# A change to a kernel

A Trainium2 kernel in raw Bass. Each change is traced through the code before it is run; then its result is given, and at the end why.

## The inputs

From the reference program:

~~~python
kernel_name = 'mk_prb_d1_jaxref_r8_c63ea5'
~~~

The reference program's inputs, by name, type and shape:

~~~text
L0_attn_x: float32 [4, 1024, 128]
L0_attn_W_attn: float32 [128, 384]
L0_attn_b_attn: float32 [384]
L0_attn_W_proj: float32 [128, 128]
L0_attn_b_proj: float32 [128]
L0_attn_score_gain: float32 []
L0_ffn_gate_w: float32 [128, 8]
L0_ffn_gate_b: float32 [8]
L0_ffn_w1: float32 [8, 128, 256]
L0_ffn_b1: float32 [8, 256]
L0_ffn_w2: float32 [8, 128, 256]
L0_ffn_b2: float32 [8, 256]
L0_ffn_wg: float32 [8, 256, 256]
L0_ffn_bg: float32 [8, 256]
L0_ffn_w3: float32 [8, 256, 128]
L0_ffn_b3: float32 [8, 128]
~~~

## The kernel

This version passes the check below. Parts that the changes do not touch are left out, as marked.

~~~python
from contextlib import ExitStack
import concourse.bass as bass
from concourse import mybir
F32 = mybir.dt.float32
BF16 = mybir.dt.bfloat16
I32 = mybir.dt.int32
ALU = mybir.AluOpType
ACT = mybir.ActivationFunctionType
AX = mybir.AxisListType.X
P = 128
LN_EPS = 1e-5
SMALL = 1e-6
HUGE = 1e30
HALF = 512
TERMS_Q = (0, 0, 1, 1, 0, 2)
TERMS_K = (0, 1, 0, 1, 2, 0)
VW = 10
SUM_R, SUM_U = 8, 9
def wait(engine, semaphore, value):
    if isinstance(value, int) and value <= 0:
        return
    engine.wait_ge(semaphore, value)
def layer_kernel(nc, x, w_attn, b_attn, w_proj, b_proj, score_gain, gate_w, gate_b,
                 w1, b1, w2, b2, wg, bg, w3, b3, out):
    B, T, C = x.shape
    E, _, F = w1.shape
    H = 16
    D = C // H
    N = B * T
    NT = N // P
    TB = T // P
    assert C == P and D == 8 and F == 2 * P
    TOPK = 2
    NX = -(-(N * TOPK + E * (P - 1)) // P)
    NX += -NX % 4
    NQ = B * H // 4
    CH = T // HALF
    STEPS = [(c, j) for c in range(CH) for j in range(TB) if P * j < HALF * (c + 1)]
    NS = len(STEPS)
    NH = 2 * NS
    LOW = [max(0, P * j - HALF * c) for c, j in STEPS]
    DIAG = [P * j >= HALF * c for c, j in STEPS]
    ND = 2 * sum(DIAG)
    masks_to = lambda y: y // NH * ND + sum(DIAG[z // 2] for z in range(y % NH + 1))
    PIECES, MCOLS = [], TB - 1
# ... lines 46 to 61 left out
    NP = len(PIECES)
    ENDS = [max(k for k in range(NS) if STEPS[k][0] == c) for c in range(CH)]
    LAST = [2 * max(k for k in range(NS) if STEPS[k][0] == c) + 1 for c in range(CH)]
    PLAN = ["V", "VA", "V", "V", "V", "VA", "V", "VA", "V", "A", "V", "", "A", "", "V", "",
            "V", "VA", "V", "VA", "V", "VA", "V", "VA"]
    PIECE_OF = [(h, e) for h in range(NH) for e in PLAN[h]]
    assert len(PIECE_OF) == NP
    R_POOL = {1, 3, 5, 7, 8, 10, 12, 14, 17, 19, 21, 23}
    RLAG, AVLAG = 2, 5
    NU, NW = 8, 8
    NSLOT, NPB = 5, 2
    QUAD_SLOTS = -(-4 * NS // NSLOT) * NSLOT
    slot_of = lambda n: n % (4 * NS) % NSLOT
    def slot_free(n):
        q, k = divmod(n, 4 * NS)
        v = q * QUAD_SLOTS + k - NSLOT
        return v // QUAD_SLOTS * 4 * NS + min(v % QUAD_SLOTS + 1, 4 * NS)
    def pieces_done(m, engine):
        q, k = divmod(m, NP)
        return q * sum(e == engine for _, e in PIECE_OF) + sum(e == engine for _, e in PIECE_OF[:k + 1])
    MID = NQ // 2 - 1
    def by_pool(i, y):
        at = i if y >= 0 or not isinstance(i, int) else i - 1
        if isinstance(at, int) and (at == MID or at == 0 and y % (2 * NH) < 2 * NH - RLAG):
            return False
        return y % NH in R_POOL
    ROUTE_M, ROUTE_PLACES, ROUTE_STEPS = 13, 30, 33
    ctx = ExitStack()
    with ctx:
        def sb(name, shape, dt=F32):
            return ctx.enter_context(nc.sbuf_tensor(name, shape, dt))
        def sem(name):
            return ctx.enter_context(nc.semaphore(name))
        def dram(name, shape, dt=F32):
            return nc.dram_tensor(name, shape, dt, kind="Internal").ap()
# ... lines 97 to 102 left out
        ident = sb("ident", [P, P])
        tri = sb("earlier", [P, P])
        ones = sb("ones", [P, P])
        causal = sb("causal", [P, P])
# ... lines 107 to 110 left out
        wa = sb("wa", [P, 3 * C])
        wgate = sb("wgate", [P, E])
# ... lines 113 to 115 left out
        bv = sb("bv", [1, C])
# ... lines 117 to 120 left out
        xn = sb("xn", [P, NT, C])
        logit = sb("logit", [P, NT, E])
# ... lines 123 to 126 left out
        msum = sb("msum", [P, NQ, 4, MCOLS])
        weights = ExitStack()
        w12, wgs, w3s, b12, bgs, b3s = [weights.enter_context(nc.sbuf_tensor(name, shape, F32)) for name, shape in (
            ("w12", [P, E, 2 * F]), ("wgs", [P, E, 2, F]), ("w3s", [P, E, 2, C]),
            ("b12", [P, E, 2 * F]), ("bgs", [P, E, F]), ("b3s", [P, E, C]))]
        weights.close()
        xr = sb("xr", [P, NT, C])
        gat = sb("gat", [P, 2, NT, C])
        sb("rest_of_weights", [P, E * (7 * F + 3 * C) - 3 * NT * C])
        bank = [ctx.enter_context(nc.psum_tensor(f"bank{i}", [P, 2, HALF], F32)) for i in range(4)]
        c_pool, c_vec = sem("constants_pool"), sem("constants_vec")
        w_in, w_ffn = sem("small_weights_in"), sem("ffn_weights_in")
        x_in, w_late = sem("x_in"), sem("late_weights_in")
        s_gain = sem("gain_sign")
        ln_v, ln_s = sem("ln_vector"), sem("ln_sqrt")
        xnb_ready, tr_done, xnT_ready = sem("xnb_ready"), sem("xn_transposed"), sem("xnT_ready")
        q_mm, k_mm, v_mm, g_mm = sem("q_mm"), sem("k_mm"), sem("v_mm"), sem("gate_mm")
        qk_f = sem("qk_float_ready")
        v_ev, lg_ev, k_mean, m_mm = sem("v_evacuated"), sem("logits_evacuated"), sem("k_mean"), sem("k_mean_mm")
        part_a, part_v = sem("part_rounded"), sem("part_rest")
        part_out, v_out = sem("parts_stored"), sem("v_stored")
        route, r_mm, r_exp = sem("route"), sem("route_mm"), sem("route_exp")
        z_out, xs_out = sem("xs_zeroed"), sem("xs_scattered")
        qk_in = [sem("quad_in0"), sem("quad_in1")]
        s_ready, u_ready, w_done, w_mask = sem("scores_ready"), sem("u_ready"), sem("w_done"), sem("w_masked")
        r_ready = [sem(f"r_ready{i}") for i in range(NW)]
        r_used, u_used = sem("r_used"), sem("u_used")
# ... lines 154 to 161 left out
        fin_in, fin_v, ms_t, rec_out = sem("final_in"), sem("final_vec"), sem("ms_transposed"), sem("rec_stored")
        y_in, yn_ready, proj = [sem("y_in0"), sem("y_in1")], sem("yn_ready"), sem("proj")
        gathered, res_half, res_out = sem("gathered"), sem("result_half"), sem("result_out")
        phase = ExitStack()
        def tmp(name, shape, dt=F32):
            return phase.enter_context(nc.sbuf_tensor(name, shape, dt))
        x_t = tmp("x_t", [P, NT, C])
        st = tmp("st", [P, NT, 6])
        mv = tmp("mv", [P, NT, 2])
        lnw = tmp("lnw", [P, 5, NT])
        xnb = tmp("xnb", [P, TB, C])
        xnT = tmp("xnT", [P, T])
        qkf = tmp("qkf", [P, 2, B, T])
        ksum = tmp("ksum", [P, 2])
        rest = tmp("rest", [P, 2, T])
        parts = tmp("parts", [P, 2, 3, T], BF16)
        vb = tmp("vb", [P, 4, TB, 4, VW])
        rt = [tmp(f"rt{i}", [P, NT, E]) for i in range(6)]
        rs = tmp("rs", [P, 12, NT])
        rx = tmp("rx", [P, NX + 4, E])
# ... lines 182 to 185 left out
        QS = [tmp(f"QS{i}", [P, 2, T], BF16) for i in range(2)]
        KS = [tmp(f"KS{i}", [P, 4, T], BF16) for i in range(2)]
        VS = [tmp(f"VS{i}", [P, TB, 4, VW]) for i in range(2)]
        yq = [tmp(f"yq{i}", [P, CH, HALF]) for i in range(2)]
        junk = [tmp(f"junk{i}", [P, HALF], BF16) for i in range(NPB)]
        OPERANDS = 2 * (T + 2 * T + TB * 4 * VW + T) + NPB * HALF // 2
        U = [tmp(f"U{i}", [P, 2, HALF]) for i in range(NU)]
        W = [tmp(f"W{i}", [P, 2, HALF]) for i in range(NW)]
        phase.close()
        phase.enter_context(nc.sbuf_tensor("operands_of_B", [P, OPERANDS], F32))
        xt = [tmp(f"xt{i}", [P, C]) for i in range(2)]
        xT = [tmp(f"xT{i}", [P, C]) for i in range(2)]
        xb = [tmp(f"xb{i}", [P, 2 * F]) for i in range(2)]
        zb = [tmp(f"zb{i}", [P, F]) for i in range(2)]
        zT = [tmp(f"zT{i}", [P, 2, P]) for i in range(2)]
        gb = [tmp(f"gb{i}", [P, F]) for i in range(2)]
        sg = [tmp(f"sg{i}", [P, F]) for i in range(2)]
# ... lines 203 to 213 left out
        flat = [bk[:, :, :].rearrange("p a n -> p (a n)") for bk in bank]
# ... lines 215 to 217 left out
        def rows_of(ap, n):
            return ap.to_broadcast([P, n])
        score = lambda n: bank[slot_of(n) // 2][:, slot_of(n) % 2, :]
        piece = lambda m: bank[2 + m % NPB][:, 1, :]
        def wait_pieces(engine):
            for e in "VA":
                engine.wait_ge(p_used[e], pieces_done(NP * NQ - 1, e))
        def experts(engine, t):
            at = 4 * (t - 1) if not isinstance(t, int) or t else 0
            return nc.values_load_multi_w_load_instructions(
                te[0:1, at:at + 8] if isinstance(at, int) else te[0:1, bass.ds(at, 8)], engines=[engine],
                min_val=0, max_val=E - 1, skip_runtime_bounds_check_because="te is a minimum with E - 1")[1]
        block = ctx.enter_context(nc.Block())
        @block.sync
        def _(sp):
# ... lines 233 to 250 left out
            def load_quad(q, par):
                for r in range(2):
                    for k in range(len(TERMS_Q)):
                        rows = slice(64 * r + D * k, 64 * r + D * (k + 1))
                        sp.dma_start(QS[par][rows, :, :], qk_q[0, q, r, TERMS_Q[k]]).then_inc(qk_in[par], 16)
                        sp.dma_start(KS[par][rows, r::2, :], qk_q[1, q, r, TERMS_K[k]]).then_inc(qk_in[par], 16)
                sp.dma_start(VS[par][:, :, :, :].rearrange("p t g n -> p t (g n)"), v_d[q]).then_inc(qk_in[par], 16)
            def store_quad(q, i, par):
                sp.wait_ge(acc_ev, (q + 1) * CH)
                for g in range(4):
                    sp.dma_start(acc_q[q, g], yq[par][32 * g:32 * g + VW, :, :].rearrange("p c n -> p (c n)"),
                                 ).then_inc(y_out[par], 16)
            sp.wait_ge(part_out, 16 * 2 * B + 1)
            sp.wait_ge(v_out, 16 * 4 * B + 1)
            sp.wait_ge(route, ROUTE_STEPS)
            sp.wait_ge(c_vec, 8)
# ... lines 267 to 271 left out
                sp.dma_start(wgs[:, e, :, :], wg[e].rearrange("(k p) n -> p k n", p=P)).then_inc(w_ffn, 16)
                sp.dma_start(w3s[:, e, :, :], w3[e].rearrange("(k p) n -> p k n", p=P)).then_inc(w_ffn, 16)
                sp.dma_start(b12[:, e, 0:F], rows_of(b1[e:e + 1], F)).then_inc(w_ffn, 16)
                sp.dma_start(b12[:, e, F:2 * F], rows_of(b2[e:e + 1], F)).then_inc(w_ffn, 16)
                sp.dma_start(bgs[:, e, :], rows_of(bg[e:e + 1], F)).then_inc(w_ffn, 16)
                sp.dma_start(b3s[:, e, :], rows_of(b3[e:e + 1], C)).then_inc(w_ffn, 16)
            with sp.Fori(0, NQ // 2 - 1) as i:
                for par in range(2):
                    store_quad(i * 2 + par, i, par)
                    sp.wait_ge(u_used, (i * 2 + (par + 1)) * NH)
                    load_quad(i * 2 + (par + 2), par)
            sp.wait_ge(xs_out, 16 * 2 * NT)
            sp.wait_ge(u_used, MID * 2 * NH)
            xs_t = xs_d.rearrange("(k p) c -> k p c", p=P)
            def ffn_sp(i, par):
                wait(sp, f["tx"], i - 1)
                sp.dma_start(xt[par][:, :], xs_t[i]).then_inc(fx[par], 16)
            for i in range(2):
                ffn_sp(i, i)
            with sp.Fori(1, NX // 2) as t:
                for par in range(2):
                    ffn_sp(t * 2 + par, par)
            for par in range(2):
                sp.wait_ge(fy[par], 16 * NX // 2)
            sp.dma_start(xr[:, :, :], x_v).then_inc(fin_in, 16)
            for par in range(2):
                store_quad(NQ - 2 + par, NQ // 2 - 1, par)
            for par in range(2):
                sp.wait_ge(y_out[par], 16 * 4 * NQ // 2)
            wait_pieces(sp)
            sp.dma_start(sums[:, 0, :], acc_d[:, SUM_R, :]).then_inc(fin_in, 16)
# ... lines 303 to 320 left out
        def _(pool):
            pool.memset(ident[:, :], 0.0).then_inc(c_pool, 1)
            pool.memset(tri[:, :], 0.0).then_inc(c_pool, 1)
            pool.memset(ones[:, :], 1.0).then_inc(c_pool, 1)
            pool.wait_ge(c_pool, 3)
            pool.affine_select(out=ident[:, :], in_=ident[:, :], compare_op=ALU.not_equal, fill=1.0, base=0,
                               pattern=[[-1, P]], channel_multiplier=1).then_inc(c_pool, 1)
# ... lines 328 to 331 left out
            pool.iota(iota8[:, :], [[1, E]], base=-E, channel_multiplier=0,
                      allow_small_or_imprecise_dtypes=True).then_inc(c_pool, 1)
            pool.iota(iota_t[:, :], [[P, NT]], base=0, channel_multiplier=0,
                      allow_small_or_imprecise_dtypes=True).then_inc(c_pool, 1)
            pool.iota(iota_x[:, :], [[1, NX + 4]], base=-1, channel_multiplier=0,
                      allow_small_or_imprecise_dtypes=True).then_inc(c_pool, 1)
            pool.wait_ge(c_pool, 9)
            with pool.Fori(0, B) as b:
                for n in range(2):
                    for s in range(2):
                        pool.wait_ge(part_a, b * 6 + (2 * n + s + 1))
                        pool.tensor_tensor(gate_p[:, 2 * n + s:2 * n + s + 1], usel[:, 0:1], usel[:, 0:1], ALU.mult)
                        full = rest[:, s, :] if n else qkf[:, s, bass.ds(b, 1), :].rearrange("p a t -> p (a t)")
                        pool.tensor_tensor(rest[:, s, :], full, parts[:, s, n, :], ALU.subtract).then_inc(part_v, 1)
            places = [(k, t) for t in range(NT) for k in range(TOPK)]
            def scatter(x):
                if x == 0:
                    pool.wait_ge(z_out, 16 * 4)
                    pool.wait_ge(route, ROUTE_STEPS)
                for k, t in places[x * len(places) // (2 * NH):(x + 1) * len(places) // (2 * NH)]:
                    pool.indirect_dma_start(xs_d, bass.IndirectOffsetOnAxis(pos[:, k, t:t + 1], 0),
                                            xn[:, t, :], None).then_inc(xs_out, 16)
            def gather(x):
                if x == 0:
                    for par in range(2):
                        pool.wait_ge(fy[par], 16 * NX // 2)
                for k, t in places[x * len(places) // (2 * NH):(x + 1) * len(places) // (2 * NH)]:
                    pool.indirect_dma_start(gat[:, k, t, :], None, ys_d,
                                            bass.IndirectOffsetOnAxis(pos[:, k, t:t + 1], 0)).then_inc(gathered, 16)
            def attention_pool(i, first, drain, move=None):
                for x in range(2 * NH):
                    if move:
                        move(x)
                    if not drain and DIAG[x % NH // 2]:
                        pool.wait_ge(w_done, i * (4 * NH) + 2 * (x + 1))
                        pool.tensor_tensor(W[x % NW][:, :, 0:P], W[x % NW][:, :, 0:P],
                                           causal[:, :].unsqueeze(1).to_broadcast([P, 2, P]),
                                           ALU.mult).then_inc(w_mask, 1)
                    y = x - 1
                    if (y < 0 and first) or (y >= 0 and drain) or not by_pool(i, y):
                        continue
                    w = HALF - LOW[y % NH // 2]
                    if DIAG[y % NH // 2]:
                        pool.wait_ge(w_mask, i * (2 * ND) + masks_to(y))
                    else:
                        pool.wait_ge(w_done, i * (4 * NH) + 2 * (y + 1))
                    pool.tensor_tensor(W[y % NW][:, :, 0:w], W[y % NW][:, :, 0:w], W[y % NW][:, :, 0:w],
                                       ALU.mult).then_inc(r_ready[y % NW], 1)
            attention_pool(0, True, False, scatter)
            with pool.Fori(1, MID) as i:
# ... lines 382 to 386 left out
        def _(act):
            act.dma_start(wa[:, :], w_attn).then_inc(w_in, 16)
            act.dma_start(gain[:, :], rows_of(score_gain, 1)).then_inc(w_in, 16)
            act.dma_start(bq[:, :], b_attn[0:C].rearrange("(p a) -> p a", a=1)).then_inc(w_in, 16)
            act.dma_start(bv[:, :], row(b_attn[2 * C:3 * C])).then_inc(w_in, 16)
            act.dma_start(wgate[:, :], gate_w).then_inc(w_in, 16)
            act.dma_start(bgate[:, :], rows_of(row(gate_b), E)).then_inc(w_late, 16)
            act.dma_start(wp[:, :], w_proj).then_inc(w_late, 16)
            act.dma_start(bp[:, :], rows_of(row(b_proj), C)).then_inc(w_late, 16)
            act.wait_ge(ln_v, 2 * B + 1)
            act.activation(lnw[:, 1, :], lnw[:, 0, :], ACT.Sqrt).then_inc(ln_s, 1)
            act.wait_ge(w_in, 16 * 5)
            act.activation(gsign[:, 0:1], gain[:, :], ACT.Sign).then_inc(s_gain, 1)
            act.activation(gsign[:, 1:2], gain[:, :], ACT.Abs).then_inc(s_gain, 1)
            act.wait_ge(s_gain, 1)
            act.activation(bq_s[:, :], bq[:, :], ACT.Copy, scale=gsign[:, 0:1]).then_inc(s_gain, 1)
            act.wait_ge(s_gain, 3)
            with act.Fori(0, B) as b:
                act.wait_ge(ln_v, b + (2 * B + 8))
                act.copy(xnb[:, :, :], xn[:, bass.ts(b, TB), :]).then_inc(xnb_ready, 1)
                act.wait_ge(tr_done, b + 1)
                act.activation(xnT[:, :], flat[0], ACT.Identity, accum_out=ksum[:, 0:1]).then_inc(xnT_ready, 1)
                act.wait_ge(m_mm, b + 1)
                act.activation(ksum[:, 1:2], bank[0][:, 1, 0:1], ACT.Copy, scale=-1.0 / T).then_inc(k_mean, 1)
                act.wait_ge(k_mm, b + 1)
                act.wait_ge(k_mean, b + 1)
                act.activation(qkf[:, 1, bass.ds(b, 1), :].rearrange("p a t -> p (a t)"), flat[2], ACT.Identity,
                               bias=ksum[:, 1:2]).then_inc(qk_f, 1)
                act.wait_ge(q_mm, b + 1)
                act.activation(qkf[:, 0, bass.ds(b, 1), :].rearrange("p a t -> p (a t)"), flat[1], ACT.Identity,
                               scale=gsign[:, 0:1], bias=bq_s[:, 0:1]).then_inc(qk_f, 1)
                act.wait_ge(g_mm, b + 1)
                act.copy(logit[:, bass.ts(b, TB), :].rearrange("p t e -> p (t e)"),
                         bank[3][:, 1, 0:TB * E]).then_inc(lg_ev, 1)
                act.wait_ge(v_mm, b + 1)
                act.wait_ge(v_out, b * 64 + 1)
                for half, b_v in enumerate((bank[3], bank[0])):
                    for hq in range(4):
                        heads = b_v[:, 0, :].rearrange("p (t q g d) -> p q t g d", q=4, g=4, d=D)[:, hq]
                        last = act.copy(vb[:, hq, half * TB // 2:(half + 1) * TB // 2, :, 0:D], heads)
                last.then_inc(v_ev, 1)
            with act.Fori(0, B) as b:
                act.wait_ge(part_out, b * 32 + 1)
                for n in range(3):
                    for s in range(2):
                        if n:
                            act.wait_ge(part_v, b * 4 + (2 * n - 1 + s))
                        full = rest[:, s, :] if n else qkf[:, s, bass.ds(b, 1), :].rearrange("p a t -> p (a t)")
                        act.copy(parts[:, s, n, :], full).then_inc(part_a, 1)
            act.wait_ge(route, ROUTE_PLACES)
            act.activation(rs[:, 5, :], rs[:, 4, :], ACT.Exp).then_inc(r_exp, 1)
            def attention_act(i, first, drain):
                for x in range(2 * NH):
                    par, h = divmod(x, NH)
                    if not drain:
                        w = HALF - LOW[h // 2]
                        wait(act, u_used, i * (2 * NH) + (x - NU + 1))
                        for r in range(2):
                            act.wait_ge(s_ready, i * (4 * NH) + (2 * x + r + 1))
# ... lines 446 to 472 left out
            def msum_at(q, g, col):
                return msum[:, q, g, col:col + 1] if isinstance(q, int) else msum[:, bass.ds(q, 1), g, col]
# ... lines 475 to 479 left out
            def ffn_act(i, par, lo, hi):
# ... lines 481 to 496 left out
                if lo >= 4 and hi > -4:
                    act.wait_ge(f["ts"], i - 3)
                    wait(act, f["my"], i - 5)
                    act.copy(sT[par][:, :, :].rearrange("p a n -> p (a n)"), bank[2][:, 0, 0:F]).then_inc(f["cs"], 1)
            for i in range(8):
                ffn_act(i, i % 2, i, 1)
# ... lines 503 to 509 left out
            attention_act(MID, True, False)
            attention_act(MID + 1, False, True)
        @block.tensor
        def _(pe):
            pe.wait_ge(c_pool, 9)
            pe.wait_ge(w_in, 16 * 5)
            with pe.Fori(0, B) as b:
                pe.wait_ge(xnb_ready, b + 1)
                for t in range(TB):
                    last = pe.transpose(flat[0][:, t * P:(t + 1) * P], xnb[:, t, :], ident[:, :])
                last.then_inc(tr_done, 1)
                pe.wait_ge(xnT_ready, b + 1)
                pe.matmul(bank[0][:, 1, 0:1], wa[:, C:2 * C], ksum[:, 0:1],
                          start=True, stop=True).then_inc(m_mm, 1)
                for s, done in ((1, k_mm), (0, q_mm)):
                    for c in range(CH):
                        last = pe.matmul(bank[1 + s][:, c, :], wa[:, s * C:(s + 1) * C],
                                         xnT[:, c * HALF:(c + 1) * HALF], start=True, stop=True)
                    last.then_inc(done, 1)
                for t in range(TB):
                    last = pe.matmul(bank[3][:, 1, t * E:(t + 1) * E], xnT[:, t * P:(t + 1) * P], wgate[:, :],
                                     start=True, stop=True)
                last.then_inc(g_mm, 1)
                for t in range(TB):
                    to = bank[0 if t >= TB // 2 else 3][:, 0, t * P % HALF:t * P % HALF + P]
                    pe.matmul(to, xnT[:, t * P:(t + 1) * P], wa[:, 2 * C:3 * C], start=True, stop=False)
                    last = pe.matmul(to, ones[0:1, :], bv[:, :], start=False, stop=True)
                last.then_inc(v_mm, 1)
            pe.wait_ge(v_ev, B)
            pe.wait_ge(route, ROUTE_M)
            m_all = rt[4][:, :, :].rearrange("p t e -> p (t e)")
            pe.matmul(bank[3][:, 0, 0:NT * E], tri[:, :], m_all, start=True, stop=True).then_inc(r_mm, 1)
            pe.matmul(bank[3][:, 1, 0:NT * E], ones[:, :], m_all, start=True, stop=True).then_inc(r_mm, 1)
            def attention_pe(i, first, drain):
                for x in range(2 * NH):
                    par, h = divmod(x, NH)
                    if not drain:
                        c, j = STEPS[h // 2]
                        lo, p = LOW[h // 2], h % 2
                        if h == 0:
                            pe.wait_ge(qk_in[par], (i + 1) * (16 * 25))
                        for r in range(2):
                            wait(pe, w_done, i * (4 * NH) + slot_free(2 * x + r))
                            pe.matmul(score(2 * x + r)[:, 0:HALF - lo], KS[par][:, 2 * p + r, P * j:P * (j + 1)],
                                      QS[par][:, p, HALF * c + lo:HALF * (c + 1)], start=True, stop=True).then_inc(s_ready, 1)
                    for m, (at_h, e) in enumerate(PIECE_OF):
                        if not drain and at_h == h:
                            before = PIECE_OF[m - NPB][1]
                            wait(pe, p_used[before], i * pieces_done(2 * NP - 1, before)
                                 + pieces_done(par * NP + m - NPB, before))
                            at = 0
                            for g, n, k, w, _ in PIECES[m]:
                                last = pe.matmul(piece(m)[:, at:at + w], QS[par][:, g // 2, P * n:P * (n + 1)],
                                                 KS[par][:, g, k:k + w], start=True, stop=True)
                                at += w
                            last.then_inc(p_ready, 1)
                    y, z = x - AVLAG, x - AVLAG - 1
                    has_r = not ((y < 0 and first) or (y >= 0 and drain))
                    has_u = not ((z < 0 and first) or (z >= 0 and drain))
                    if has_r:
                        pe.wait_ge(r_ready[y % NW], i * (2 * NH // NW) + (y // NW + 1))
                    if has_u and z % NH not in LAST:
                        average(z, U[z % NU], True).then_inc(u_used, 1)
                    if has_r:
                        if STEPS[y % NH // 2][1] == 0 and y % 2 == 0:
                            wait(pe, acc_ev, i * (2 * CH) + (y // NH * CH + STEPS[y % NH // 2][0]))
                        average(y, W[y % NW], False).then_inc(r_used, 1)
                        if y % NH in LAST:
                            average(y, U[y % NU], True).then_inc(u_used, 1)
            def average(y, src, of_u):
                c, j = STEPS[y % NH // 2]
                lo = LOW[y % NH // 2]
                for r in range(2):
                    g = y % 2 * 2 + r
                    last = pe.matmul(bank[3][32 * g:32 * g + VW, 0, lo:HALF],
                                     usel[:, :] if of_u else VS[y // NH % 2][:, j, g, :], src[:, r, 0:HALF - lo],
                                     start=(j == 0 and not of_u), stop=(y % NH // 2 in ENDS and of_u),
                                     skip_group_check=True)
                return last
            pe.wait_ge(route, ROUTE_STEPS)
            attention_pe(0, True, False)
            with pe.Fori(1, MID) as i:
                attention_pe(i, False, False)
            attention_pe(MID, False, True)
            for e in "VA":
                pe.wait_ge(p_used[e], MID * pieces_done(2 * NP - 1, e))
            pe.wait_ge(w_done, MID * 4 * NH)
            pe.wait_ge(w_ffn, 16 * 8 * E)
            def ffn_pe(i, t, par, lo, hi, expert):
                o = 1 - par
                if hi > 0:
                    pe.wait_ge(fx[par], (t + 1) * 16)
                    wait(pe, f["cx"], i)
                    pe.transpose(bank[0][:, 0, 0:P], xt[par][:, :], ident[:, :]).then_inc(f["tx"], 1)
                if lo >= 1 and hi > -1:
                    e = expert(1)
# ... lines 606 to 671 left out
        def _(vec):
            vec.memset(usel[:, :], 0.0).then_inc(c_vec, 1)
            vec.memset(msum[:, :, :, :], 0.0).then_inc(c_vec, 1)
            vec.memset(vb[:, :, :, :, :], 0.0).then_inc(c_vec, 1)
            vec.wait_ge(c_vec, 3)
            vec.memset(usel[:, SUM_U:SUM_U + 1], 1.0).then_inc(c_vec, 1)
            vec.memset(vb[:, :, :, :, SUM_R], 1.0).then_inc(v_out, 1)
            vec.memset(gate_v[:, :], 0.0).then_inc(part_out, 1)
            with vec.Fori(0, B) as b:
                tile = lambda t: bass.ds(b * TB + t, 1)
                vec.wait_ge(x_in, b * 16 + 16)
                for t in range(TB):
                    last = vec.bn_stats(st[:, tile(t), :].rearrange("p a c -> p (a c)"),
                                        x_t[:, tile(t), :].rearrange("p a c -> p (a c)"))
                last.then_inc(ln_v, 1)
                vec.wait_ge(ln_v, b * 2 + 1)
                vec.memset(gate_v[:, :], 0.0)
                for t in range(TB):
                    last = vec.bn_aggr(mv[:, tile(t), :].rearrange("p a c -> p (a c)"),
                                       st[:, tile(t), :].rearrange("p a c -> p (a c)"))
                last.then_inc(ln_v, 1)
            vec.wait_ge(ln_v, 2 * B)
            vec.tensor_scalar(lnw[:, 0, :], mv[:, :, 1], LN_EPS, None, ALU.add).then_inc(ln_v, 1)
            vec.wait_ge(ln_s, 1)
            vec.reciprocal(lnw[:, 2, :], lnw[:, 1, :]).then_inc(ln_v, 1)
            vec.wait_ge(ln_v, 2 * B + 2)
            vec.tensor_tensor(lnw[:, 3, :], lnw[:, 0, :], lnw[:, 2, :], ALU.mult).then_inc(ln_v, 1)
            vec.wait_ge(ln_v, 2 * B + 3)
            vec.tensor_tensor(lnw[:, 4, :], lnw[:, 3, :], lnw[:, 1, :], ALU.add).then_inc(ln_v, 1)
# ... lines 701 to 715 left out
            def chain(*instructions):
                steps[0] += 1
                instructions[-1].then_inc(route, 1)
                vec.wait_ge(route, steps[0])
# ... lines 720 to 767 left out
                  vec.tensor_scalar(te[:, :], rxs[:, :], float(E - 1), None, ALU.min))
            chain(*[vec.tensor_tensor(to, rt[3][:, :, :], chosen[:, :, :], ALU.mult)
                    for to, chosen in ((rt[0][:, :, :], rt[2]), (rt[1][:, :, :], rt[5]))])
            chain(*[vec.tensor_reduce(rs[:, 7 + k, :], rt[k][:, :, :], AX, ALU.add) for k in range(TOPK)])
            chain(vec.tensor_copy(pos[:, :, :], rs[:, 7:9, :]))
            assert steps[0] == ROUTE_PLACES, steps
            vec.wait_ge(r_exp, 1)
            chain(vec.tensor_scalar(rs[:, 6, :], rs[:, 5, :], 1.0, None, ALU.add))
            chain(vec.reciprocal(prob[:, :, 0], rs[:, 6, :]))
            chain(vec.tensor_tensor(prob[:, :, 1], rs[:, 5, :], prob[:, :, 0], ALU.mult))
            assert steps[0] == ROUTE_STEPS, steps
            def attention_vec(i):
                for x in range(2 * NH):
                    par, h = divmod(x, NH)
                    for m, (at_h, e) in enumerate(PIECE_OF):
                        if at_h == h and e == "V":
                            q = i * 2 + par
                            vec.wait_ge(p_ready, q * NP + (m + 1))
                            at = 0
                            for g, n, k, w, col in PIECES[m]:
                                to = msum[:, q, g, col:col + 1] if isinstance(q, int) else msum[:, bass.ds(q, 1), g, col]
                                last = vec.tensor_scalar(junk[m % NPB][:, at:at + w], piece(m)[:, at:at + w], 0.0, None,
                                                         ALU.max, ALU.add, accum_out=to)
                                at += w
                            last.then_inc(p_used["V"], 1)
                    w = HALF - LOW[h // 2]
                    wait(vec, r_used, i * (2 * NH) + (x - NW + 1))
                    for r in range(2):
                        vec.wait_ge(u_ready, i * (4 * NH) + (2 * x + r + 1))
                        vec.scalar_tensor_tensor(W[x % NW][:, r, 0:w], score(2 * x + r)[:, 0:w], 0.0,
                                                 U[x % NU][:, r, 0:w], ALU.max, ALU.mult).then_inc(w_done, 1)
            vec.wait_ge(part_out, 16 * 2 * B + 1)
            vec.wait_ge(v_out, 16 * 4 * B + 1)
            for par in range(2):
                vec.memset(QS[par][:, :, :], 0.0).then_inc(c_vec, 1)
                vec.memset(KS[par][:, :, :], 0.0).then_inc(c_vec, 1)
            attention_vec(0)
            with vec.Fori(1, MID) as i:
                attention_vec(i)
            vec.wait_ge(w_ffn, 16 * 8 * E)
            def ffn_vec(i, t, par, lo, hi, expert):
                o = 1 - par
                if lo >= 1 and hi > -1:
                    e = expert(1)
                    vec.wait_ge(f["mx"], i)
                    vec.tensor_tensor(xb[o][:, :], bank[0][:, 1, :], b12[:, bass.ds(e, 1), :].rearrange("p a n -> p (a n)"),
                                      ALU.add).then_inc(f["bx"], 1)
                    vec.wait_ge(f["bx"], i)
                    wait(vec, f["tz"], i - 2)
                    vec.tensor_tensor(zb[o][:, :], xb[o][:, 0:F], xb[o][:, F:2 * F], ALU.mult).then_inc(f["z"], 1)
                if lo >= 3 and hi > -3:
                    e = expert(3)
                    vec.wait_ge(f["mg"], i - 2)
                    wait(vec, f["sl"], i - 4)
                    vec.tensor_tensor(gb[o][:, :], bank[1][:, 1, 0:F], bgs[:, bass.ds(e, 1), :].rearrange("p a n -> p (a n)"),
                                      ALU.add).then_inc(f["bg"], 1)
                if lo >= 5:
                    e = expert(5)
                    vec.wait_ge(f["my"], i - 4)
                    wait(vec, fy[o], (t + (par - 7) // 2 + 1) * 16)
                    vec.tensor_tensor(yb[o][:, :], bank[2][:, 1, 0:C], b3s[:, bass.ds(e, 1), :].rearrange("p a n -> p (a n)"),
                                      ALU.add).then_inc(f["by"], 1)
# ... lines 830 to 835 left out
                    ffn_vec(t * 4 + k, t * 2 + k // 2, k % 2, 9, 1, lambda back: es[k - back + 5])
            es = experts(mybir.EngineType.DVE, NX // 4)
            for i in range(NX, NX + 5):
                ffn_vec(i, i // 2, i % 2, 9, NX - i, lambda back: es[min(i - NX - back + 5, 7)])
            for par in range(2):
                vec.wait_ge(fy[par], 16 * NX // 2)
            attention_vec(MID)
            vec.wait_ge(s_gain, 2)
            vec.reciprocal(gsign[:, 2:3], gsign[:, 1:2]).then_inc(s_gain, 1)
            wait_pieces(vec)
            by_n = msum[:, :, :, :].rearrange("p q g n -> p n (q g)")
            cut = MCOLS - (TB - 1)
            vec.memset(mrow[:, TB - 1, :], 0.0)
# ... lines 849 to 852 left out
            n64 = B * H
            vec.tensor_tensor(fw[:, 1, :], sums[:, 1, :], flat[3][0:n64, :], ALU.add).then_inc(fin_v, 1)
            vec.wait_ge(fin_v, 1)
            vec.tensor_scalar(fw[:, 2, :], fw[:, 1, :], 2.0 / T, SMALL, ALU.mult, ALU.add).then_inc(fin_v, 1)
            vec.wait_ge(fin_v, 2)
            vec.wait_ge(s_gain, 4)
            vec.tensor_scalar(fw[:, 1, :], fw[:, 2, :], gsign[0:n64, 2:3], None, ALU.mult).then_inc(fin_v, 1)
            vec.wait_ge(fin_v, 3)
            vec.tensor_tensor(fw[:, 2, :], fw[:, 1, :], fw[:, 1, :], ALU.mult).then_inc(fin_v, 1)
# ... lines 862 to 884 left out
_INS = ["L0_attn_x", "L0_attn_W_attn", "L0_attn_b_attn", "L0_attn_W_proj", "L0_attn_b_proj", "L0_attn_score_gain",
        "L0_ffn_gate_w", "L0_ffn_gate_b", "L0_ffn_w1", "L0_ffn_b1", "L0_ffn_w2", "L0_ffn_b2", "L0_ffn_wg",
        "L0_ffn_bg", "L0_ffn_w3", "L0_ffn_b3"]
def kernel(**inputs):
# ... lines 889 to 893 left out
    for name in _INS:
# ... lines 895 to 898 left out
        args.append(nc.dram_tensor("in_" + name, a.shape, mybir.dt.from_np(a.dtype), kind="ExternalInput").ap())
    shape = np.asarray(inputs["L0_attn_x"]).shape
    args.append(nc.dram_tensor("out", shape, F32, kind="ExternalOutput").ap())
# ... lines 902 to 905 left out
~~~

## The check

Each version is built for the chip and then run in the instruction-level simulator with its race detector on. The run must end, and the outputs must be finite and agree with the reference within bounds. A version can fail by a data race, a semaphore race, a deadlock, NaN or inf, wrong values, a read of memory that it has not written, or a refusal by the build. The simulator fills memory that was never written with NaN and refuses most reads of bytes that still belong to an earlier tile.

## Change 1, to the kernel above

~~~diff
--- before.py
+++ after.py
@@ -130,9 +130,15 @@
             ("w12", [P, E, 2 * F]), ("wgs", [P, E, 2, F]), ("w3s", [P, E, 2, C]),
             ("b12", [P, E, 2 * F]), ("bgs", [P, E, F]), ("b3s", [P, E, C]))]
         weights.close()
+        x_t, xnT_all = [weights.enter_context(nc.sbuf_tensor(name, shape, F32)) for name, shape in (
+            ("x_t", [P, NT, C]), ("xnT_all", [P, B, T]))]
+        xnb = [weights.enter_context(nc.sbuf_tensor(f"xnb{i}", [P, TB, C], F32)) for i in range(2)]
+        xnT = [weights.enter_context(nc.sbuf_tensor(f"xnT{i}", [P, T], F32)) for i in range(2)]
+        weights.close()
         xr = sb("xr", [P, NT, C])
         gat = sb("gat", [P, 2, NT, C])
         sb("rest_of_weights", [P, E * (7 * F + 3 * C) - 3 * NT * C])
+        xt = [sb(f"xt{i}", [P, C]) for i in range(2)]
         bank = [ctx.enter_context(nc.psum_tensor(f"bank{i}", [P, 2, HALF], F32)) for i in range(4)]
         c_pool, c_vec = sem("constants_pool"), sem("constants_vec")
         w_in, w_ffn = sem("small_weights_in"), sem("ffn_weights_in")
@@ -140,6 +146,7 @@
         s_gain = sem("gain_sign")
         ln_v, ln_s = sem("ln_vector"), sem("ln_sqrt")
         xnb_ready, tr_done, xnT_ready = sem("xnb_ready"), sem("xn_transposed"), sem("xnT_ready")
+        xnT_kept = sem("xnT_kept")
         q_mm, k_mm, v_mm, g_mm = sem("q_mm"), sem("k_mm"), sem("v_mm"), sem("gate_mm")
         qk_f = sem("qk_float_ready")
         v_ev, lg_ev, k_mean, m_mm = sem("v_evacuated"), sem("logits_evacuated"), sem("k_mean"), sem("k_mean_mm")
@@ -165,14 +172,12 @@
         phase = ExitStack()
         def tmp(name, shape, dt=F32):
             return phase.enter_context(nc.sbuf_tensor(name, shape, dt))
-        x_t = tmp("x_t", [P, NT, C])
         st = tmp("st", [P, NT, 6])
         mv = tmp("mv", [P, NT, 2])
         lnw = tmp("lnw", [P, 5, NT])
-        xnb = tmp("xnb", [P, TB, C])
-        xnT = tmp("xnT", [P, T])
         qkf = tmp("qkf", [P, 2, B, T])
-        ksum = tmp("ksum", [P, 2])
+        ksum = tmp("ksum", [P, B])
+        k_off = tmp("k_off", [P, 1])
         rest = tmp("rest", [P, 2, T])
         parts = tmp("parts", [P, 2, 3, T], BF16)
         vb = tmp("vb", [P, 4, TB, 4, VW])
@@ -193,7 +198,6 @@
         W = [tmp(f"W{i}", [P, 2, HALF]) for i in range(NW)]
         phase.close()
         phase.enter_context(nc.sbuf_tensor("operands_of_B", [P, OPERANDS], F32))
-        xt = [tmp(f"xt{i}", [P, C]) for i in range(2)]
         xT = [tmp(f"xT{i}", [P, C]) for i in range(2)]
         xb = [tmp(f"xb{i}", [P, 2 * F]) for i in range(2)]
         zb = [tmp(f"zb{i}", [P, F]) for i in range(2)]
@@ -275,22 +279,26 @@
                 sp.dma_start(b12[:, e, F:2 * F], rows_of(b2[e:e + 1], F)).then_inc(w_ffn, 16)
                 sp.dma_start(bgs[:, e, :], rows_of(bg[e:e + 1], F)).then_inc(w_ffn, 16)
                 sp.dma_start(b3s[:, e, :], rows_of(b3[e:e + 1], C)).then_inc(w_ffn, 16)
-            with sp.Fori(0, NQ // 2 - 1) as i:
+            def next_quad(i, par):
+                store_quad(i * 2 + par, i, par)
+                sp.wait_ge(u_used, i * (2 * NH) + (par + 1) * NH)
+                load_quad(i * 2 + (par + 2), par)
+            with sp.Fori(0, MID - 1) as i:
                 for par in range(2):
-                    store_quad(i * 2 + par, i, par)
-                    sp.wait_ge(u_used, (i * 2 + (par + 1)) * NH)
-                    load_quad(i * 2 + (par + 2), par)
+                    next_quad(i, par)
+            next_quad(MID - 1, 0)
             sp.wait_ge(xs_out, 16 * 2 * NT)
-            sp.wait_ge(u_used, MID * 2 * NH)
             xs_t = xs_d.rearrange("(k p) c -> k p c", p=P)
             def ffn_sp(i, par):
                 wait(sp, f["tx"], i - 1)
                 sp.dma_start(xt[par][:, :], xs_t[i]).then_inc(fx[par], 16)
             for i in range(2):
                 ffn_sp(i, i)
+            store_quad(2 * MID - 1, MID - 1, 1)
             with sp.Fori(1, NX // 2) as t:
                 for par in range(2):
                     ffn_sp(t * 2 + par, par)
+            load_quad(NQ - 1, 1)
             for par in range(2):
                 sp.wait_ge(fy[par], 16 * NX // 2)
             sp.dma_start(xr[:, :, :], x_v).then_inc(fin_in, 16)
@@ -336,7 +344,7 @@
             pool.iota(iota_x[:, :], [[1, NX + 4]], base=-1, channel_multiplier=0,
                       allow_small_or_imprecise_dtypes=True).then_inc(c_pool, 1)
             pool.wait_ge(c_pool, 9)
-            with pool.Fori(0, B) as b:
+            with pool.Fori(0, B // 2) as b:
                 for n in range(2):
                     for s in range(2):
                         pool.wait_ge(part_a, b * 6 + (2 * n + s + 1))
@@ -362,7 +370,7 @@
                 for x in range(2 * NH):
                     if move:
                         move(x)
-                    if not drain and DIAG[x % NH // 2]:
+                    if not drain and not move and DIAG[x % NH // 2]:
                         pool.wait_ge(w_done, i * (4 * NH) + 2 * (x + 1))
                         pool.tensor_tensor(W[x % NW][:, :, 0:P], W[x % NW][:, :, 0:P],
                                            causal[:, :].unsqueeze(1).to_broadcast([P, 2, P]),
@@ -401,30 +409,40 @@
             act.wait_ge(s_gain, 1)
             act.activation(bq_s[:, :], bq[:, :], ACT.Copy, scale=gsign[:, 0:1]).then_inc(s_gain, 1)
             act.wait_ge(s_gain, 3)
+            with act.Fori(0, B // 2) as i:
+                for par in range(2):
+                    act.wait_ge(ln_v, i * 2 + (2 * B + 8 + par))
+                    act.copy(xnb[par][:, :, :], xn[:, bass.ds(i * 2 * TB + par * TB, TB), :]).then_inc(xnb_ready, 1)
+                for par in range(2):
+                    act.wait_ge(tr_done, i * 2 + par + 1)
+                    act.activation(xnT[par][:, :], flat[par], ACT.Identity,
+                                   accum_out=ksum[:, bass.ds(i * 2 + par, 1)]).then_inc(xnT_ready, 1)
+                for par in range(2):
+                    act.wait_ge(g_mm, i * 2 + par + 1)
+                    act.copy(logit[:, bass.ds(i * 2 * TB + par * TB, TB), :].rearrange("p t e -> p (t e)"),
+                             bank[par][:, 0, 0:TB * E]).then_inc(lg_ev, 1)
+                for par in range(2):
+                    act.wait_ge(xnT_ready, i * 2 + par + 1)
+                    act.copy(xnT_all[:, bass.ds(i * 2 + par, 1), :].rearrange("p a t -> p (a t)"),
+                             xnT[par][:, :]).then_inc(xnT_kept, 1)
+                for par in range(2):
+                    act.wait_ge(v_mm, i * 2 + par + 1)
+                    act.wait_ge(v_out, i * 128 + par * 64 + 1)
+                    for hq in range(4):
+                        heads = flat[2 + par].rearrange("p (t q g d) -> p q t g d", q=4, g=4, d=D)[:, hq]
+                        last = act.copy(vb[:, hq, :, :, 0:D], heads)
+                    last.then_inc(v_ev, 1)
             with act.Fori(0, B) as b:
-                act.wait_ge(ln_v, b + (2 * B + 8))
-                act.copy(xnb[:, :, :], xn[:, bass.ts(b, TB), :]).then_inc(xnb_ready, 1)
-                act.wait_ge(tr_done, b + 1)
-                act.activation(xnT[:, :], flat[0], ACT.Identity, accum_out=ksum[:, 0:1]).then_inc(xnT_ready, 1)
                 act.wait_ge(m_mm, b + 1)
-                act.activation(ksum[:, 1:2], bank[0][:, 1, 0:1], ACT.Copy, scale=-1.0 / T).then_inc(k_mean, 1)
+                act.activation(k_off[:, :], bank[2][:, 0, 0:1], ACT.Copy, scale=-1.0 / T).then_inc(k_mean, 1)
                 act.wait_ge(k_mm, b + 1)
                 act.wait_ge(k_mean, b + 1)
-                act.activation(qkf[:, 1, bass.ds(b, 1), :].rearrange("p a t -> p (a t)"), flat[2], ACT.Identity,
-                               bias=ksum[:, 1:2]).then_inc(qk_f, 1)
+                act.activation(qkf[:, 1, bass.ds(b, 1), :].rearrange("p a t -> p (a t)"), flat[0], ACT.Identity,
+                               bias=k_off[:, 0:1]).then_inc(qk_f, 1)
                 act.wait_ge(q_mm, b + 1)
                 act.activation(qkf[:, 0, bass.ds(b, 1), :].rearrange("p a t -> p (a t)"), flat[1], ACT.Identity,
                                scale=gsign[:, 0:1], bias=bq_s[:, 0:1]).then_inc(qk_f, 1)
-                act.wait_ge(g_mm, b + 1)
-                act.copy(logit[:, bass.ts(b, TB), :].rearrange("p t e -> p (t e)"),
-                         bank[3][:, 1, 0:TB * E]).then_inc(lg_ev, 1)
-                act.wait_ge(v_mm, b + 1)
-                act.wait_ge(v_out, b * 64 + 1)
-                for half, b_v in enumerate((bank[3], bank[0])):
-                    for hq in range(4):
-                        heads = b_v[:, 0, :].rearrange("p (t q g d) -> p q t g d", q=4, g=4, d=D)[:, hq]
-                        last = act.copy(vb[:, hq, half * TB // 2:(half + 1) * TB // 2, :, 0:D], heads)
-                last.then_inc(v_ev, 1)
+            act.wait_ge(qk_f, 2 * B + 2)
             with act.Fori(0, B) as b:
                 act.wait_ge(part_out, b * 32 + 1)
                 for n in range(3):
@@ -513,33 +531,41 @@
         def _(pe):
             pe.wait_ge(c_pool, 9)
             pe.wait_ge(w_in, 16 * 5)
-            with pe.Fori(0, B) as b:
-                pe.wait_ge(xnb_ready, b + 1)
-                for t in range(TB):
-                    last = pe.transpose(flat[0][:, t * P:(t + 1) * P], xnb[:, t, :], ident[:, :])
-                last.then_inc(tr_done, 1)
-                pe.wait_ge(xnT_ready, b + 1)
-                pe.matmul(bank[0][:, 1, 0:1], wa[:, C:2 * C], ksum[:, 0:1],
-                          start=True, stop=True).then_inc(m_mm, 1)
-                for s, done in ((1, k_mm), (0, q_mm)):
-                    for c in range(CH):
-                        last = pe.matmul(bank[1 + s][:, c, :], wa[:, s * C:(s + 1) * C],
-                                         xnT[:, c * HALF:(c + 1) * HALF], start=True, stop=True)
-                    last.then_inc(done, 1)
-                for t in range(TB):
-                    last = pe.matmul(bank[3][:, 1, t * E:(t + 1) * E], xnT[:, t * P:(t + 1) * P], wgate[:, :],
-                                     start=True, stop=True)
-                last.then_inc(g_mm, 1)
-                for t in range(TB):
-                    to = bank[0 if t >= TB // 2 else 3][:, 0, t * P % HALF:t * P % HALF + P]
-                    pe.matmul(to, xnT[:, t * P:(t + 1) * P], wa[:, 2 * C:3 * C], start=True, stop=False)
-                    last = pe.matmul(to, ones[0:1, :], bv[:, :], start=False, stop=True)
-                last.then_inc(v_mm, 1)
+            with pe.Fori(0, B // 2) as i:
+                for par in range(2):
+                    pe.wait_ge(xnb_ready, i * 2 + par + 1)
+                    for t in range(TB):
+                        last = pe.transpose(flat[par][:, t * P:(t + 1) * P], xnb[par][:, t, :], ident[:, :])
+                    last.then_inc(tr_done, 1)
+                for par in range(2):
+                    pe.wait_ge(xnT_ready, i * 2 + par + 1)
+                    for t in range(TB):
+                        last = pe.matmul(bank[par][:, 0, t * E:(t + 1) * E], xnT[par][:, t * P:(t + 1) * P], wgate[:, :],
+                                         start=True, stop=True)
+                    last.then_inc(g_mm, 1)
+                for par in range(2):
+                    for t in range(TB):
+                        to = flat[2 + par][:, t * P:(t + 1) * P]
+                        pe.matmul(to, xnT[par][:, t * P:(t + 1) * P], wa[:, 2 * C:3 * C], start=True, stop=False)
+                        last = pe.matmul(to, ones[0:1, :], bv[:, :], start=False, stop=True)
+                    last.then_inc(v_mm, 1)
             pe.wait_ge(v_ev, B)
             pe.wait_ge(route, ROUTE_M)
             m_all = rt[4][:, :, :].rearrange("p t e -> p (t e)")
             pe.matmul(bank[3][:, 0, 0:NT * E], tri[:, :], m_all, start=True, stop=True).then_inc(r_mm, 1)
             pe.matmul(bank[3][:, 1, 0:NT * E], ones[:, :], m_all, start=True, stop=True).then_inc(r_mm, 1)
+            with pe.Fori(0, B) as b:
+                pe.wait_ge(xnT_kept, b + 1)
+                for s, done in ((1, k_mm), (0, q_mm)):
+                    pe.wait_ge(qk_f, b * 2 + 2 - s)
+                    if s == 1:
+                        pe.matmul(bank[2][:, 0, 0:1], wa[:, C:2 * C], ksum[:, bass.ds(b, 1)],
+                                  start=True, stop=True).then_inc(m_mm, 1)
+                    for c in range(CH):
+                        last = pe.matmul(bank[1 - s][:, c, :], wa[:, s * C:(s + 1) * C],
+                                         xnT_all[:, bass.ds(b, 1), c * HALF:(c + 1) * HALF].rearrange("p a t -> p (a t)"),
+                                         start=True, stop=True)
+                    last.then_inc(done, 1)
             def attention_pe(i, first, drain):
                 for x in range(2 * NH):
                     par, h = divmod(x, NH)
@@ -587,6 +613,7 @@
                                      skip_group_check=True)
                 return last
             pe.wait_ge(route, ROUTE_STEPS)
+            pe.wait_ge(qk_f, 2 * B + 2)
             attention_pe(0, True, False)
             with pe.Fori(1, MID) as i:
                 attention_pe(i, False, False)
@@ -677,6 +704,7 @@
             vec.memset(usel[:, SUM_U:SUM_U + 1], 1.0).then_inc(c_vec, 1)
             vec.memset(vb[:, :, :, :, SUM_R], 1.0).then_inc(v_out, 1)
             vec.memset(gate_v[:, :], 0.0).then_inc(part_out, 1)
+            vec.memset(rest[:, 0, 0:1], 0.0).then_inc(qk_f, 2)
             with vec.Fori(0, B) as b:
                 tile = lambda t: bass.ds(b * TB + t, 1)
                 vec.wait_ge(x_in, b * 16 + 16)
@@ -776,7 +804,18 @@
             chain(vec.reciprocal(prob[:, :, 0], rs[:, 6, :]))
             chain(vec.tensor_tensor(prob[:, :, 1], rs[:, 5, :], prob[:, :, 0], ALU.mult))
             assert steps[0] == ROUTE_STEPS, steps
-            def attention_vec(i):
+            with vec.Fori(B // 2, B) as b:
+                for n in range(2):
+                    for s in range(2):
+                        vec.wait_ge(part_a, b * 6 + (2 * n + s + 1))
+                        full = rest[:, s, :] if n else qkf[:, s, bass.ds(b, 1), :].rearrange("p a t -> p (a t)")
+                        vec.tensor_tensor(rest[:, s, :], full, parts[:, s, n, :], ALU.subtract).then_inc(part_v, 1)
+            def attention_vec(i, masks=False):
+                def mask(x):
+                    if masks and x >= 0 and DIAG[x % NH // 2]:
+                        vec.wait_ge(w_done, i * (4 * NH) + 2 * (x + 1))
+                        vec.tensor_tensor(W[x % NW][:, :, 0:P], W[x % NW][:, :, 0:P],
+                                          causal[:, :].unsqueeze(1).to_broadcast([P, 2, P]), ALU.mult).then_inc(w_mask, 1)
                 for x in range(2 * NH):
                     par, h = divmod(x, NH)
                     for m, (at_h, e) in enumerate(PIECE_OF):
@@ -796,12 +835,14 @@
                         vec.wait_ge(u_ready, i * (4 * NH) + (2 * x + r + 1))
                         vec.scalar_tensor_tensor(W[x % NW][:, r, 0:w], score(2 * x + r)[:, 0:w], 0.0,
                                                  U[x % NU][:, r, 0:w], ALU.max, ALU.mult).then_inc(w_done, 1)
+                    mask(x - 1)
+                mask(2 * NH - 1)
             vec.wait_ge(part_out, 16 * 2 * B + 1)
             vec.wait_ge(v_out, 16 * 4 * B + 1)
             for par in range(2):
                 vec.memset(QS[par][:, :, :], 0.0).then_inc(c_vec, 1)
                 vec.memset(KS[par][:, :, :], 0.0).then_inc(c_vec, 1)
-            attention_vec(0)
+            attention_vec(0, True)
             with vec.Fori(1, MID) as i:
                 attention_vec(i)
             vec.wait_ge(w_ffn, 16 * 8 * E)
@@ -839,7 +880,7 @@
                 ffn_vec(i, i // 2, i % 2, 9, NX - i, lambda back: es[min(i - NX - back + 5, 7)])
             for par in range(2):
                 vec.wait_ge(fy[par], 16 * NX // 2)
-            attention_vec(MID)
+            attention_vec(MID, True)
             vec.wait_ge(s_gain, 2)
             vec.reciprocal(gsign[:, 2:3], gsign[:, 1:2]).then_inc(s_gain, 1)
             wait_pieces(vec)
~~~

### Trace

1. Hunks in order.
 - Buffers: `x_t`, `xnT_all`, `xnb[2]`, `xnT[2]` go into the weights' bytes, and `xt` becomes a lasting tensor.
 - New semaphore `xnT_kept`.
 - `ksum` becomes [P, B]; `k_off` is new; `x_t`, `xnb`, `xnT` leave the first phase, and `xt` leaves the overlay.
 - SP: `next_quad`; the last par 1 store and load straddle the xt loop, and the wait `u_used, MID * 2 * NH` goes.
 - Pool: the rest loop covers `B // 2` batches, and causal masks are skipped while `move` is set.
 - ACT: transposes, gate and v run in batch pairs, then a second loop makes q and k.
 - PE: the same split, q and k after the routing matmuls; waits on `qk_f`.
 - Vector: a memset adds 2 to `qk_f`; a rest loop for `B // 2..B-1` follows the routing; masks come with `masks=True`.

2. Sizes. `flat[0]` holds 1024 columns and receives T columns, so T = 1024, TB = 8, CH = 2. The name `n64 = B * H` gives B = 4, hence NT = 32, NQ = 16, MID = 7. The new early tensors take 4096 + 4096 + 2048 + 2048 = 12288 words. The range reserved by `xr`, `gat` and `rest_of_weights` is E*(7F+3C) words, and `xr` plus `gat` alone cover 12288. They fit. Do the weight loads hit them too early? SP first waits for `part_out`, `v_out` and `route`. The last parts need q and k of every batch, and the last v store needs the last v matmul, so the early readers have finished. The first lines of the weight loop are left out.

3. ACT and PE, pair loop, trip i = 0. ACT fills `xnb[0]`, `xnb[1]`; PE transposes to `flat[0]`, `flat[1]` after `xnb_ready` 1 and 2. ACT waits `tr_done` 1, 2 and writes `xnT`. PE waits `xnT_ready` before the gate matmuls overwrite columns 0:64 of the same bank. v goes to `flat[2]`, `flat[3]`, untouched until then. ACT waits `g_mm`, `v_mm`, and `v_out` at 1 and 65. On trip i = 1 ACT fills `xnb` again only after its own `tr_done` and `v_mm` waits, and PE's `xnb_ready` 3 follows ACT's earlier evacuations; ScalarE's queue is strict FIFO by the Trainium skill's PSUM page. No conflicting pair appears.

4. Group flags in v: does `start=True` for tile t+1 damage tile t? The skill's PSUM page says it clears bits and not data over the bank, and tile t has already received its `ones`/`bv` matmul. Values stand.

5. Second loop. `qk_f` starts at 2 from the memset of `rest`. At b = 0 PE waits 1 (s = 1) and 2 (s = 0). At b = 1 it waits 3, the k evacuation of b = 0, and 4, the q evacuation. At b = 3 it waits 7 and 8. After the last batch the count is 2 + 8 = 10 = `2 * B + 2`. ACT's increments follow PE matmuls that waited on `qk_f`, so Vector's increment is always first. Banks match: `bank[1 - s]` puts k in `flat[0]` and q in `flat[1]`, as ACT reads them. The mean sits in `bank[2]`, and `k_off` is guarded by `k_mean`. A wait on `qk_f` inside left-out lines cannot be judged.

6. Who fills `xnT_all` before PE reads it? ACT copies under `xnT_ready`, increments `xnT_kept`, and PE waits `b + 1`. Closed.

7. Rest loops. Pool serves b = 0, 1 and raises `part_v` to 8. Vector serves b = 2, 3. ACT's loop still runs all four batches:
 `with act.Fori(0, B) as b:` … `if n: act.wait_ge(part_v, b * 4 + (2 * n - 1 + s))`.
 At b = 2, n = 0 ACT makes `part_a` 13 and 14. At n = 1, s = 0 it waits for `part_v` ≥ 2*4 + 1 = 9. Pool stops at 8, so the ninth increment must come from Vector's new loop.

8. Can Vector reach that loop? It stands after `assert steps[0] == ROUTE_STEPS`. Before it on the same engine:
 `vec.wait_ge(r_exp, 1)` and then three chain steps.
 The increment of `r_exp` is ACT's: `act.activation(rs[:, 5, :], rs[:, 4, :], ACT.Exp).then_inc(r_exp, 1)`. In ACT's program this line comes after the whole parts loop, behind `act.wait_ge(route, ROUTE_PLACES)`. The diff moves neither line: its ACT hunk ends in the unchanged head of the parts loop, and its next hunk is in the tensor block.

9. Does something break the circle? ACT stands at `part_v` ≥ 9 with b = 2. Vector reaches `ROUTE_PLACES` = 30 and stands at `r_exp` ≥ 1. Vector's first `part_v` increment lies behind `r_exp`; ACT's `r_exp` lies behind `part_v` 9. Pool has left its loop and, in `scatter(0)`, waits for `route` ≥ 33, which Vector cannot supply. SP waits on parts that will not be made. PE waits for `route` ≥ `ROUTE_STEPS` or stands behind it. A queue does not pass a blocked wait. With B = 2 the same circle would arise at b = 1, so the exact B does not matter.
 Before the change Pool served all B batches, Pool's loop did not depend on `r_exp`, and ACT could finish its loop and reach Exp. Moving half the work to Vector made the cycle.

10. Is the stall reached on every schedule? The earlier routing needs `r_mm`, which PE issues after `v_ev` = 4 and `route` ≥ 13, with no need of q or k. ACT reaches b = 2 after `part_out` ≥ 65, which needs only batches 0 and 1 stored. Nothing in the printed order lets either side avoid its wait.

11. Remaining places. SP: the loop covers i = 0..5, `next_quad(6, 0)` stores 12 and loads 14; 13 is stored and 15 loaded later, so `qk_in` still totals eight loads per parity, 25 DMAs each. The dropped `u_used` wait protected `xt` over U/W, and `xt` is now its own bytes; the load of quad 15 comes after the `tx` waits, which PE signals after its attention work. Vector masks wait on `w_done` `2 * (x + 1)` after both rows; the count of `w_mask` stays one per diagonal step, from Pool or Vector. The left-out Pool calls for MID are not visible. The increment by 2 is the one builder question: the skill's overview says compute semaphores step by 1, yet does not say that a larger step is refused.

12. Weighing. Buffer overlays, PSUM reuse and `qk_f` counts close. The ACT–Vector cycle over `part_v` 9 and `r_exp` 1 is certain on every schedule and lies before attention begins. A refusal over the step of 2 is only possible. Forecast: the run stops in a deadlock, with ACT in the parts loop at batch 2 and Vector before its last routing steps.

Verdict before the run: it deadlocks (chance of passing: 3 in 100).

### Result

The version deadlocked.

~~~text
DeadlockException: Deadlock detected!
simulate(): machine quiescent with 9 timeline(s) still parked — deadlock:
  Core 0: DVE waits for ACT, ACT waits for DVE.
  The program has branches, so an instruction said to be still to come may never run.
  Core 0: DVE is stuck at I-6840 (TensorScalarPtr, kernel.py:803): route_exp (Sem128) is 0 and must be >= 1. ACT I-1590 (Activation, kernel.py:455) would add 1, but comes 10 instructions after I-1574, where ACT is stuck.
  Core 0: ACT is stuck at I-1574 (TensorCopy, kernel.py:453): part_rest (Sem123) is 8 and must be >= 9. DVE I-6856 (TensorTensor, kernel.py:812) would add 1, but comes 7 instructions after I-6840, where DVE is stuck; 3 more instructions would add to it.
  Core 0: PL is stuck at I-779 (RegisterMove, just before kernel.py:360): route (Sem126) is 30 and must be >= 33. DVE I-6840 (TensorScalarPtr, kernel.py:803) would add 1, but DVE is stuck at it; 2 more instructions would add to it.
  Core 0: SP is stuck at I-9307 (FusedRegOps, just before kernel.py:254): part_rounded (Sem122) is 14 and must be >= 17. ACT I-1555 (TensorCopy, kernel.py:453) adds 1 on each pass of its loop, and ACT is stuck in that loop at I-1574; 5 more instructions would add to it.
  Core 0: PE is stuck at I-3566 (EventSemaphore, just before kernel.py:579): route (Sem126) is 30 and must b
~~~

## Trying a fix

Steps 8 and 9 found it: ACT's line holds `part_rest` 8 of 9, DVE's holds `route_exp` 0 of 1, PL's holds `route` 30 of 33; the PE line is cut. Vector must supply `part_v` before waiting for `r_exp`, so its rest loop moves ahead and ACT's order stays.

~~~diff
--- before.py
+++ after.py
@@ -800,9 +800,4 @@
             chain(vec.tensor_copy(pos[:, :, :], rs[:, 7:9, :]))
             assert steps[0] == ROUTE_PLACES, steps
-            vec.wait_ge(r_exp, 1)
-            chain(vec.tensor_scalar(rs[:, 6, :], rs[:, 5, :], 1.0, None, ALU.add))
-            chain(vec.reciprocal(prob[:, :, 0], rs[:, 6, :]))
-            chain(vec.tensor_tensor(prob[:, :, 1], rs[:, 5, :], prob[:, :, 0], ALU.mult))
-            assert steps[0] == ROUTE_STEPS, steps
             with vec.Fori(B // 2, B) as b:
                 for n in range(2):
@@ -811,4 +806,9 @@
                         full = rest[:, s, :] if n else qkf[:, s, bass.ds(b, 1), :].rearrange("p a t -> p (a t)")
                         vec.tensor_tensor(rest[:, s, :], full, parts[:, s, n, :], ALU.subtract).then_inc(part_v, 1)
+            vec.wait_ge(r_exp, 1)
+            chain(vec.tensor_scalar(rs[:, 6, :], rs[:, 5, :], 1.0, None, ALU.add))
+            chain(vec.reciprocal(prob[:, :, 0], rs[:, 6, :]))
+            chain(vec.tensor_tensor(prob[:, :, 1], rs[:, 5, :], prob[:, :, 0], ALU.mult))
+            assert steps[0] == ROUTE_STEPS, steps
             def attention_vec(i, masks=False):
                 def mask(x):
~~~

Vector reaches `route` 30 without q or k, then answers `part_a` 13 to 16 and 19 to 22, raising `part_v` to 16. ACT can finish its parts, run Exp and release the last three routing steps. Counts and space stay as they were. The risk is a fault hidden until now: attention and the experts have not run with the shifted overlays, the Vector masks or the split quad loads. Their printed orders close, so passing is likely. Chance of passing: 84 in 100.

The patched version passed the check.

The run confirms the cure, and with it the shifted overlays, Vector masks and split quad loads together, none tested alone; the patched version was not run on a chip. The moved loop adds no order beyond need and gives up no printed overlap: Exp already followed all of ACT's parts loop, so the last three routing steps had to come after these subtractions anyway. By the printed waits, another place to mend was ACT's wait for `ROUTE_PLACES` with its Exp: moved ahead of the parts loop, it would break the same circle, since `route` reaches 30 without Vector's subtractions (not run).

## Why change 1 failed

The deciding rule comes from the code: each engine's program passes its waits in order, so an increment cannot be placed behind a wait whose own supply needs it. In the passing kernel Pool's loop served all batches and needed nothing from Vector's `r_exp` steps, so ACT always reached Exp. The overview page gives each engine its own instruction stream, synchronized only through semaphores, so a chip would hang as well (not run).

The trace in hindsight. The forecast was right. Steps 7 to 9 decided it, and their counts hold.

The result settles that the build accepted the increment of 2 on `qk_f`, the doubt of steps 11 and 12; it does not settle the chip. Step 10 said PE's routing matmuls need no q or k; `route` reaching 30 fits that. The pass of the patched version leaves the closures of steps 2 to 6 and 11 unopposed in the simulator.

Step 2 rested in part on left-out lines of the weight loads, step 5 on possible `qk_f` waits there, and step 11 on the left-out Pool calls for MID.

To carry over. When part of a producer loop moves to another engine, list every wait that stands before its new place and check that what feeds those waits does not need the moved increments first, either directly or through another engine.
